# A change to a kernel

A Trainium2 kernel in raw Bass. Each change is traced through the code before it is run; then its result is given, and at the end why.

## The inputs

The reference program's inputs, by name, type and shape:

~~~text
x: float32 [64, 64, 256]
cond_1024: float32 [64, 256]
mask_Bx1x1xS_ff0: float32 [64, 1, 1, 64]
L0_cond_c_attn_w: float32 [256, 768]
L0_cond_c_attn_b: float32 [768]
L0_cond_c_proj_w: float32 [256, 256]
L0_cond_c_proj_b: float32 [256]
L0_cond_uk_w: float32 [256, 256]
L0_cond_uk_b: float32 [256]
L0_cond_uv_w: float32 [256, 256]
L0_cond_uv_b: float32 [256]
L0_attn_Wq: float32 [256, 256]
L0_attn_bq: float32 [256]
L0_attn_Wk: float32 [256, 256]
L0_attn_bk: float32 [256]
L0_attn_Wv: float32 [256, 256]
L0_attn_bv: float32 [256]
L0_attn_gamma: float32 [256]
L0_attn_beta: float32 [256]
L0_cond2_Wx: float32 [256, 1024]
L0_cond2_Wh: float32 [256, 1024]
L0_cond2_b: float32 [1024]
L0_ffn_w_gate: float32 [704, 256]
L0_ffn_w_up: float32 [704, 256]
L0_ffn_w_down: float32 [256, 704]
~~~

## The kernel

This version passes the check below. Parts that the changes do not touch are left out, as marked.

~~~python
from contextlib import ExitStack
import concourse.bass as bass
from concourse import mybir
from concourse.alu_op_type import AluOpType as ALU
F32 = mybir.dt.float32
F16 = mybir.dt.float16
BF16 = mybir.dt.bfloat16
ACT = mybir.ActivationFunctionType
AX = mybir.AxisListType
B = 64
S = 64
D = 256
# ... lines 13 to 15 left out
BLK = 16
P = 128
C = D // P
NT = B * S // P
# ... lines 20 to 27 left out
BIAS_C = sum(n for _, n, _ in BIASES)
W_A = 32.0
W_P = 32.0
W_L = 16.0
# ... lines 32 to 45 left out
class Tile:
    def __init__(self, loop, b):
        self.loop, self.b, self.parity = loop, b, b % 2
    def number(self):
        return self.b if self.loop is None else self.loop * 2 + self.b
    def pair(self):
        return self.b // 2 if self.loop is None else self.loop + self.b // 2
    def count(self, nth=1, per=1, back=0):
        c = per * (self.b - back) + nth
        return c if self.loop is None else self.loop * (2 * per) + c
    def pair_count(self, back=0):
        c = 16 * (self.b // 2 - back + 1)
        return c if self.loop is None else self.loop * 16 + c
def after(eng, sem, value):
    if isinstance(value, int) and value <= 0:
        return
    eng.wait_ge(sem, value)
def pipeline(eng, depth, step, first=4):
    last = NT - 2
    def at(n):
        step([Tile(None, n - k) if 0 <= n - k < NT else None for k in range(depth)])
    for n in range(first):
        at(n)
    with eng.Fori(0, (last - first) // 2) as loop:
        for odd in range(2):
            step([Tile(loop, first + odd - k) for k in range(depth)])
    for n in range(last, NT + depth - 1):
        at(n)
def blocks(t, n, p=P):
    return t[0:p, 0:n].rearrange("p (b k) -> p b k", k=BLK)
def spread(t, n, p=P):
    return t[0:p, 0:n // BLK, None].to_broadcast([p, n // BLK, BLK])
class Fp4:
    STEPS = 6
    SCALED = 4
    def __init__(self, sb, name, n, room=None, small=None):
        self.n = n
        self.amax, self.inverse = small or (sb(f"{name}_amax", [P, n // BLK]), sb(f"{name}_inverse", [P, n // BLK]))
        self.scale = sb(f"{name}_scale", [P, n // BLK])
        self.value, self.magnet = room or (sb(f"{name}_value", [P, n]), sb(f"{name}_magnet", [P, n], BF16))
    def magnitude(self, act, n):
        return act.activation(self.magnet[:, 0:n], self.value[:, 0:n], ACT.Abs, scale=MAGIC)
    def round(self, dve, src, n, work, count, magnet_ready, ready_count, steps=range(1, STEPS + 1)):
        v, mag = self.value[:, 0:n], self.magnet[:, 0:n]
        nb = n // BLK
        src = src.rearrange("p (b k) -> p b k", k=BLK)
        run = {
            1: lambda: dve.tensor_reduce(self.amax[:, 0:nb], src, AX.X, ALU.max, apply_absolute_value=True),
            2: lambda: dve.tensor_scalar(self.scale[:, 0:nb], self.amax[:, 0:nb], 1.0 / 6.0, 1e-12, ALU.mult, ALU.max),
            3: lambda: dve.reciprocal(self.inverse[:, 0:nb], self.scale[:, 0:nb]),
            4: lambda: dve.scalar_tensor_tensor(out=blocks(self.value, n), in0=src, scalar=NUDGE,
                                                in1=spread(self.inverse, n), op0=ALU.mult, op1=ALU.mult),
            5: lambda: dve.scalar_tensor_tensor(out=v, in0=mag, scalar=1.25 * MAGIC, in1=v, op0=ALU.max, op1=ALU.subtract),
            6: lambda: dve.scalar_tensor_tensor(out=v, in0=mag, scalar=1.25 * MAGIC, in1=v, op0=ALU.max, op1=ALU.subtract),
# ... lines 100 to 109 left out
def program(nc, ctx, inp, out):
# ... lines 111 to 114 left out
    def sem(name):
        return ctx.enter_context(nc.semaphore(name))
    pair01 = ctx.enter_context(nc.psum_tensor("bank01", [P, 2 * 512], F32))
    bank2 = ctx.enter_context(nc.psum_tensor("bank2", [P, 512], F32))
    bank = [pair01[:, 0:512], pair01[:, 512:1024], bank2[:, :]]
    wide = ctx.enter_context(nc.psum_tensor("bank345", [P, 3 * 512], F32))
    bank += [wide[:, 512 * i:512 * i + 512] for i in range(3)]
    pair67 = ctx.enter_context(nc.psum_tensor("bank67", [P, 2 * 512], F32))
    bank += [pair67[:, 0:512], pair67[:, 512:1024]]
    o_ps = [bank[4 + e][:, 0:2 * (HD + 1) * (H // 2)].rearrange("p (h m n) -> p h m n", m=2, n=HD + 1) for e in range(2)]
    o_wide = wide[:, 512:1536].rearrange("p (e n) -> p e n", e=2)
    o_part = lambda m, n: o_wide[:, :, 0:2 * (HD + 1) * (H // 2)].rearrange("p e (h m n) -> p e h m n", m=2, n=HD + 1)[:, :, :, m, 0:n]
# ... lines 127 to 133 stand in the diff
    x1_steps = x1_dram.rearrange("(b s) d -> s b d", s=S)
    out_steps = out.rearrange("b s d -> s b d")
    bias_dram = nc.dram_tensor("bias_rows", (3, 3 * D + 3 * D + G4), BF16, kind="Internal").ap()
    vimg_dram = nc.dram_tensor("image_values", (B, H * (HD + 1)), F32, kind="Internal").ap()
    vimg_sides = vimg_dram.rearrange("(n e) c -> e n c", e=2)
    ident = sb("ident", [P, P])
    ident16 = sb("ident16", [P, P], F16)
    head_mask = sb("head_mask", [P, P])
    head_col = sb("head_col", [P, P // HD])
    causal = sb("causal", [P, KEYS])
    ones_bf = sb("ones_bf", [96, P], BF16)
    neg_half = sb("neg_half", [P, 1])
# ... lines 146 to 172 left out
    x_in = sb("x_in", [P, C, 2 * P])
# ... lines 174 to 179 left out
    add_mask = sb("add_mask", [P, NT, KEYS])
# ... lines 181 to 187 left out
    onT16 = sb("onT16", [P, 2, D], F16)
# ... lines 189 to 191 left out
    k2 = sb("k2", [P, D])
    v2 = sb("v2", [P, C, P + 2])
# ... lines 194 to 206 left out
    x_res = sb("x_res", [P, 2, D])
# ... lines 208 to 216 left out
    lstm_bias_rows = x_in.rearrange("p c r -> p (c r)")
# ... lines 218 to 220 left out
    fp4_x = Fp4(sb, "x", D, small=(bank[2][:, 0:D // BLK], bank[2][:, D // BLK:2 * D // BLK]))
    fp4_h = Fp4(sb, "h", FF, (prob[:, :, :].rearrange("p h k -> p (h k)")[:, 0:FF],
                              qk16[:, :, :, :].rearrange("p h s d -> p (h s d)").bitcast(BF16)[:, 0:FF]), small=(wide[:, 2 * FF:2 * FF + FF // BLK], wide[:, 2 * FF + FF // BLK:2 * FF + 2 * FF // BLK]))
    xq = sb("xq", [P, D])
    xq_split = sb("xq_split", [P, 2, D], F16)
# ... lines 226 to 239 left out
    fp4_w = {k: Fp4(sb, f"w_{k}", FFC * D, (ffn_room[:, FFC * D * i:FFC * D * (i + 1)],
                                            hqT16[:, 0].rearrange("p a k n -> p (a k n)").bitcast(BF16)))
             for i, k in enumerate(FP4_JOBS)}
    names = """ident_zero v16_zero consts_pool consts_dve w_ps w_hi w_done bias_work bias_stored split_hi scaled_w ffn_ps ffn_hi ffn_done
        cond_ps img_ps img_work kimg_ps vimg_ready vimg_stored setup_done quant_w
        xT_hi xT_lo qk_ps qkv_ps qk_hi qk_again qk_split v_hi v_lo kimg_in
        mask_ready scores_ps masked max_ready shifted probs p_hi p_lo img_part pv_ps sp_passed pe_passed dve_passed
        o_copied o_seeded o_sums o_added o_norm onT_ps onT_hi onT_lo y_ps y_sb yT_ps yT_hi yT_lo q2_ps q2_sb kv2_ps k2_sb v2_sb
        kv_ps kv_masked ctx_ps den_ready den_inv ctx_div resid stats_ready mean_ready var_ready
        rstd_ready neg_ready offset_ready z_ready zg_ready xb_ready x1_ready x1_hi x1_lo x1T_in
        bias_in gates_ps sig_if sig_o tanh_g i_g cell_ready tanh_c h_ready h_hi h_lo
        hT_ps magnet_w magnet_x magnet_h up_sb quant_x xq_ready xq_hi xq_lo b_passed b_zero gate_ps up_ps gate_sig_ready gate_done hid_ready
        quant_h h_parts hq_hi hq_lo down_ps out_ready""".split()
    s = {name: sem(name) for name in names}
# ... lines 254 to 260 stand in the diff
    qkT_in = sem("qkT_in")
    pT_in = [sem(f"pT_in{e}") for e in range(2)]
    x1_loaded = [sem(f"x1_loaded{i}") for i in range(2)]
    out_stored = [sem(f"out_stored{i}") for i in range(2)]
    w_loaded = {k: sem(f"w_loaded_{k}") for k in ("img_b",) +
                ("attn", "proj", "wx", "wh", "wq", "wk", "wv", "uk", "uv", "gate", "up", "down", "small", "cond", "bias_cols", "lstm_rows",
                 "bias")}
    block = ctx.enter_context(nc.Block())
    rows = lambda w: w.rearrange("(c p) n -> p c n", p=P)
    JOBS = ["attn", "uk", "uv", "proj", "wq", "wk", "wv"]
    prob_room = prob[:, :, :].rearrange("p h k -> p (h k)")
# ... lines 272 to 275 left out
    for k in FP4_JOBS:
        raw_of[k] = fp4_w[k].value
    def raw(k, c, n):
        return raw_of[k][:, 0:c * n].rearrange("p (c n) -> p c n", c=c)
    def units(k):
# ... lines 281 to 284 left out
        if k in ("wq", "wk", "wv", "uk", "uv"):
# ... lines 286 to 291 left out
            else:
                at = D * ("wq", "wk", "wv").index(k)
                found.append((tr, ps, lin16[:, 0, :, at:at + D], lin16[:, 1, :, at:at + D], W_L))
# ... lines 295 to 328 left out
    def unit_source(eng, k, u, i_ps):
        if i_ps is None:
# ... lines 331 to 334 left out
    def ffn_units(t4, place):
        return FFN_AT.get((t4.b, place), []) if t4 and t4.loop is None else []
    FFN_AT = {(NT - 2, "outer"): range(0, 2), (NT - 2, "heads"): range(2, 4), (NT - 1, "outer"): range(4, 6),
              (NT - 1, "ctx"): range(6, 8), (NT - 1, "mean"): range(8, 10), (NT - 1, "end"): range(10, 12)}
    SCALE_AT = {1: "down", 3: "gate", 5: "up"}
    parts3 = ((0, 0), (0, 1), (1, 0))
    def mask_count(t):
        c = 32 * (t.b // 2 + 1)
        return c if t.loop is None else t.loop * 32 + c
    def hold(eng, sem, value, passed):
        if isinstance(value, int) and value <= 0:
            return
        eng.wait_ge(sem, value)
# ... lines 348 to 350 left out
    def out_count(t):
        c = 32 * (t.b // 2)
        return c if t.loop is None else t.loop * 32 + c
    def x_of(t):
        return x_in[:, :, P * t.parity:P * t.parity + P]
    def x_part(t, part):
        return xT16[:, t.parity, part, :].rearrange("p (c r) -> p c r", c=C)
    def lo_part(dve, dst, src, factor, high):
        return dve.scalar_tensor_tensor(out=dst, in0=src, scalar=factor, in1=high, op0=ALU.mult, op1=ALU.subtract)
    @block.sync
    def _(sp):
# ... lines 362 to 370 left out
        for (name, n, _), b in zip(BIASES, (attn_b, proj_b, bk, bv, lstm_b)):
# ... lines 372 to 383 left out
        sp.dma_start(x_in[:, :, :], x_cols_pairs[0]).then_inc(x_loaded, 16)
# ... lines 385 to 401 left out
                sp.dma_start(raw(k, FFC, D)[:, 0:FFC - 1, :],
                             w[0:P * (FFC - 1), :].rearrange("(c p) n -> p c n", p=P)).then_inc(w_loaded[k], 16)
                sp.dma_start(raw(k, FFC, D)[0:FFR, FFC - 1, :], w[P * (FFC - 1):FF, :]).then_inc(w_loaded[k], 16)
        def probs_turn(t, e):
            hold(sp, s["p_lo"], t.count(e + 1, 2), "sp_passed")
            hold(sp, s["pv_ps"], t.count(e + 1, 2, back=1), "sp_passed")
            r = slice(8 * e, 8 * e + 8)
            sp.dma_start_transpose(pT[:, r, :], p16[:, r].rearrange("p h i k -> p (h i k)")).then_inc(pT_in[e], 16)
        def image_values(t):
            hold(sp, s["img_part"], t.count(2, 2, back=2), "sp_passed")
            for b in range(2):
# ... lines 413 to 427 stand in the diff
                hold(sp, s["scores_ps"], t1.count(2, 2, back=1), "sp_passed")
                for b in range(2):
                    r = slice(64 * b, 64 * b + 64)
                    sp.dma_start_transpose(qkT[:, b, :, 0:S], qk16[r].rearrange("p h s d -> p (h s d)")).then_inc(qkT_in, 16)
                if t1.loop is None and t1.b == 0:
                    sp.wait_ge(s["vimg_ready"], 1)
                    sp.dma_start(vimg_dram, vimg_rows[:, :, :].rearrange("b h c -> b (h c)")).then_inc(s["vimg_stored"], 16)
# ... lines 435 to 448 stand in the diff
            sp.dma_start(lstm_bias_rows[B * h:B * h + B, :].rearrange("p (j u) -> p j u", j=4),
                         lstm_b.rearrange("(j h u) -> h j u", j=4, h=2)[h].partition_broadcast(B)).then_inc(w_loaded["lstm_rows"], 16)
        for q in range(2):
            sp.wait_ge(x1_stored[q], 16 * NT // 2)
        def step(tiles):
            _, t2, _, t4, t5 = tiles
            if t4:
                q = t4.parity
                after(sp, s["out_ready"], t4.count(back=2))
                if t4.loop is None and t4.b == 0:
                    sp.wait_ge(s["ffn_done"], len(ffn_plan))
                    sp.wait_ge(s["b_zero"], 1)
                for e in range(2):
                    sp.dma_start(x1_res[64 * e:64 * e + 64, q, :], x1_steps[t4.number() * 2 + e]).then_inc(x1_loaded[q], 16)
            if t2:
                hold(sp, s["xq_lo"], t2.count(), "b_passed")
                hold(sp, s["up_ps"], t2.count(back=1), "b_passed")
                for c in range(C):
                    sp.dma_start_transpose(xqT16[:, c, :, :].rearrange("p a (e b) -> p (a e) b", e=2),
                                           xq_split[64 * c:64 * c + 64, :, :].rearrange("p a n -> p (a n)")).then_inc(xqT_in, 16)
# ... lines 469 to 473 left out
            if t5:
                q = t5.parity
                sp.wait_ge(s["out_ready"], t5.count())
                for e in range(2):
                    sp.dma_start(out_steps[t5.number() * 2 + e], out_rows[64 * e:64 * e + 64, q, :]).then_inc(out_stored[q], 16)
        pipeline(sp, 5, step, first=6)
        for q in range(2):
            sp.wait_ge(out_stored[q], 16 * NT)
    @block.gpsimd
    def _(pool):
# ... lines 484 to 508 left out
        def shift(t, e):
            r = slice(8 * e, 8 * e + 8)
            pool.wait_ge(s["max_ready"], t.count(e + 1, 2))
            pool.tensor_tensor(prob[:, r, :], prob[:, r, :], row_max[:, r, None].to_broadcast([P, 8, KEYS]),
                               ALU.subtract).then_inc(s["shifted"], 1)
        def probs_lo(t, e):
            r = slice(8 * e, 8 * e + 8)
            pool.wait_ge(s["p_hi"], t.count(e + 1, 2))
            pool.tensor_tensor(p16[:, r, 1, :], prob[:, r, 0:S], p16[:, r, 0, :], ALU.subtract).then_inc(s["p_lo"], 1)
        def image_part(t, e):
            pool.wait_ge(s["probs"], t.count(e + 1, 2))
            if e == 0:
                pool.wait_ge(vimg_loaded, t.count(per=32, nth=32))
                after(pool, s["o_seeded"], t.count(back=2))
            weight = prob[:, 8 * e:8 * e + 8, S:KEYS].rearrange("p (s r) k -> p s r k", s=2)
            pool.tensor_tensor(halves(o_img[:, t.parity], e), halves(vimg_in[:, t.parity], e), weight.to_broadcast([P, 2, 4, HD + 1]),
                               ALU.mult).then_inc(s["img_part"], 1)
        def step(tiles):
            t1, t2, _, t4, t5 = tiles
            if t2:
                shift(t2, 0)
            if t1:
                after(pool, s["scores_ps"], t1.count(2, 2, back=1))
                pool.tensor_copy(qkT[:, :, H // 2:H, S:KEYS].rearrange("p b g o -> p g (b o)"),
                                 kimgT[:, :, bass.ds(t1.number() * 2, 2)]).then_inc(s["kimg_in"], 1)
            if t5:
                pool.wait_ge(s["mean_ready"], t5.count())
                after(pool, s["rstd_ready"], t5.count(back=1))
                after(pool, s["z_ready"], t5.count(back=1))
                pool.tensor_tensor(var_eps[:, :], mean_var[:, 1:2], eps_ln[:, :], ALU.add).then_inc(s["var_ready"], 1)
                pool.wait_ge(s["var_ready"], t5.count())
                pool.tensor_tensor(rstd[:, :], var_eps[:, :], neg_half[:, :], ALU.pow).then_inc(s["rstd_ready"], 1)
# ... lines 541 to 553 stand in the diff
                after(pool, x1_stored[t5.parity], t5.pair_count(back=1))
# ... lines 555 to 561 stand in the diff
                    k = SCALE_AT[t4.b]
                    f, n = FP4_JOBS.index(k), N_FP4[k]
                    pool.wait_ge(s["quant_w"], Fp4.STEPS * (f + 1))
                    pool.tensor_tensor(blocks(fp4_w[k].value, n), blocks(fp4_w[k].value, n), spread(fp4_w[k].scale, n),
                                       ALU.mult).then_inc(s["scaled_w"], 1)
                pool.wait_ge(s["ctx_div"], t4.count())
                pool.wait_ge(s["y_sb"], t4.count())
                after(pool, s["z_ready"], t4.count(back=1))
                pool.tensor_tensor(res_rows[:, :], ctx_rows[:, :], y_rows[:, t4.parity, :], ALU.add).then_inc(s["resid"], 1)
# ... lines 571 to 581 stand in the diff
                after(pool, s["hq_lo"], t4.count(back=1))
# ... lines 583 to 591 stand in the diff
                pool.wait_ge(s["h_parts"], t4.count(2, 2))
                after(pool, hqT_in[1], t4.count(per=16, nth=16, back=1))
                if t1:
                    pool.wait_ge(s["h_ready"], t1.count(2, 2))
                pool.tensor_tensor(blocks(hq_split[:, 1], FF), blocks(fp4_h.value, FF), spread(h_fine, FF),
                                   ALU.mult).then_inc(s["hq_lo"], 1)
        pipeline(pool, 4, step)
    @block.tensor
    def _(pe):
        pe.wait_ge(s["consts_pool"], 1)
        pe.wait_ge(w_loaded["cond"], 16)
        for c in range(C):
            last = pe.transpose(bank[6][:, B * c:B * c + B], cond_sb[:, P * c:P * c + P], ident[0:B, 0:B])
        last.then_inc(s["cond_ps"], 1)
        ps_units = [p for p in plan if p[3] is not None]
# ... lines 607 to 634 left out
        def bias(dst, name, lo, hi):
            pe.matmul(dst, ones_bf[:, :], bias_bf[name][:, lo:hi], start=True, stop=False, skip_group_check=True)
        def qk(t):
            pe.wait_ge(s["xT_lo"], t.count())
            if t.loop is None and t.b == 0:
# ... lines 640 to 645 left out
            product(bank[2], lambda a, c: xT16[:, t.parity, a, P * c:P * c + P], lambda b, c: attn16[:, b, c, 0:2 * D], False)\
                .then_inc(s["qk_ps"], 1)
        def v_twice(t, h):
# ... lines 649 to 652 left out
            for c in range(C):
                for a, b in parts3:
                    for copy in range(2):
                        last = pe.matmul(bank[3][64 * copy:64 * copy + 64, D * h:D * h + D],
                                         xT16[:, t.parity, a, P * c + 64 * h:P * c + 64 * h + 64], attn16[:, b, c, 2 * D:3 * D],
# ... lines 658 to 660 left out
        def scores(t, e):
            if e == 0:
                hold(pe, qkT_in, t.count(per=32, nth=32), "pe_passed")
# ... lines 664 to 672 left out
        def attend(t, e):
            pe.wait_ge(pT_in[e], t.count(per=16, nth=16))
# ... lines 675 to 677 left out
            for side in range(2):
                for r in range(4):
                    for b in range(2):
                        q = slice(64 * b, 64 * b + 64)
                        last = pe.matmul(o_ps[e][q, 2 * r + side, :, :], pT[:, 8 * e + 4 * side + r, q],
                                         v16[:, t.parity, b, :, 8 * e + 2 * r + side, 0:HD + 1], start=True, stop=True,
# ... lines 684 to 690 left out
        def project(t):
            pe.wait_ge(s["onT_lo"], t.count())
            bias(bank[6][:, 0:D], "proj", 0, D)
            product(bank[6][:, 0:D], lambda a, c: onT16[:, a, P * c:P * c + P], lambda b, c: proj16[:, b, c, :],
                    False).then_inc(s["y_ps"], 1)
# ... lines 696 to 702 left out
        def linear_kv(t):
            bias(bank[6], "kv2", 0, 2 * D)
            product(bank[6], lambda a, c: yT16[:, a, P * c:P * c + P], lambda b, c: lin16[:, b, c, D:3 * D],
                    False).then_inc(s["kv2_ps"], 1)
        def outer(t):
            for q in ("k2_sb", "v2_sb", "q2_sb"):
                pe.wait_ge(s[q], t.count())
            for m in range(C):
                for b in range(2):
                    r = slice(64 * b, 64 * b + 64)
                    last = pe.matmul(bank[7 - b][:, (P + 2) * m:(P + 2) * (m + 1)], k2[r, P * m:P * m + P], v2[r, m, :],
                                     start=True, stop=True, skip_group_check=True)
            last.then_inc(s["kv_ps"], 1)
# ... lines 716 to 724 left out
        def ffn_transpose(t4, place):
            for i in ffn_units(t4, place):
                if i == 0:
                    pe.wait_ge(s["scaled_w"], len(FP4_JOBS))
                    pe.wait_ge(s["o_norm"], NT)
# ... lines 730 to 745 left out
        def lstm_products(t, e, chunks=range(C)):
            at = t.number() * 2 + e
# ... lines 748 to 762 left out
        def step(tiles):
            t1, t2, t3, t4, t5 = tiles
# ... lines 765 to 779 left out
            if t3:
                if t2:
                    pe.wait_ge(s["masked"], t2.count(2, 2))
                rows_transpose(t3, bank[0], o_rows[:, :, :].rearrange("p h d -> p (h d)"), "o_norm", "onT_ps")
# ... lines 784 to 795 left out
            if t3:
                rows_transpose(t3, bank[6][:, D:2 * D], y_rows[:, t3.parity, :], "y_sb", "yT_ps")
# ... lines 798 to 807 left out
        def gate_up(t, part):
            if part == 0:
                pe.wait_ge(xqT_in, t.count(per=32, nth=32))
                after(pe, s["hid_ready"], t.count(back=1))
            if part == 2:
                after(pe, s["quant_h"], t.count(Fp4.SCALED, Fp4.STEPS, back=1))
# ... lines 814 to 818 left out
        def h_transpose(t, e):
            pe.wait_ge(s["h_ready"], t.count(e + 1, 2))
            pe.transpose(bank[6][:, P * e:P * e + P], h_rows[:, t.parity, e, :], ident[:, :]).then_inc(s["hT_ps"], 1)
        def down(t):
            dst = bank[7][:, 0:D]
            after(pe, s["out_ready"], t.count(back=1))
            for part, pairs in ((0, ((0, 0), (0, 1))), (1, ((1, 0),))):
                pe.wait_ge(hqT_in[part], t.count(per=16, nth=16))
                for k in range(FFC):
                    for a, m in pairs:
                        last = pe.matmul(dst, hqT16[:, t.parity, a, k, :], dn16[:, m, k, :], start=k == 0 and (a, m) == (0, 0),
                                         stop=k == FFC - 1 and a == 1, skip_group_check=True)
            last.then_inc(s["down_ps"], 1)
        pe.wait_ge(s["x1T_in"], 16 * NT)
        pe.wait_ge(s["ffn_done"], len(ffn_plan))
        lstm_products(Tile(None, 0), 0).then_inc(s["gates_ps"], 1)
        def step(tiles):
            t1, _, t3, _, t5 = tiles
# ... lines 837 to 851 left out
            if t1 and t1.b < NT - 1:
# ... lines 853 to 856 left out
            if t1 and t1.b < NT - 1:
                lstm_products(Tile(None, t1.b + 1), 0, [1])
        for n in range(NT + 4):
            step([Tile(None, n - k) if 0 <= n - k < NT else None for k in range(5)])
    @block.scalar
    def _(act):
        for k, u, i, i_ps in plan:
            src = unit_source(act, k, u, i_ps)
            if u[3] is None:
                continue
            act.activation(u[2], src, ACT.Copy, scale=u[4]).then_inc(s["w_hi"], 1)
        def split_hi(k, dst):
            loaded(act, k)
            act.activation(dst[:, 0], raw(k, C, G4), ACT.Copy).then_inc(s["split_hi"], 1)
        def magnet(k):
            act.wait_ge(s["quant_w"], FP4_JOBS.index(k) * Fp4.STEPS + Fp4.SCALED)
# ... lines 873 to 875 left out
        def chore(t, place):
            if t and t.loop is None and (t.b, place) in chores:
                chores[t.b, place]()
        def x_hi(t):
            act.wait_ge(x_loaded, t.pair_count())
            after(act, s["qkv_ps"], t.count(back=2))
            act.copy(x_part(t, 0), x_of(t)).then_inc(s["xT_hi"], 1)
        def hi(t, dst, src, ready, done, free=None):
            act.wait_ge(s[ready], t.count())
            if free:
                after(act, s[free], t.count(back=1))
            act.copy(dst, src).then_inc(s[done], 1)
        def exp(t, e):
            act.wait_ge(s["shifted"], t.count(e + 1, 2))
            r = slice(8 * e, 8 * e + 8)
            act.activation(prob[:, r, :], prob[:, r, :], ACT.Exp, scale=1.0 / SCORE).then_inc(s["probs"], 1)
        def probs_hi(t, e):
            r = slice(8 * e, 8 * e + 8)
            act.wait_ge(s["probs"], t.count(e + 1, 2))
            after(act, pT_in[e], t.count(per=16, nth=16, back=1))
            act.copy(p16[:, r, 0, :], prob[:, r, 0:S]).then_inc(s["p_hi"], 1)
        def ffn_hi(t4, *places):
            for i in [i for place in places for i in ffn_units(t4, place)]:
                act.wait_ge(s["ffn_ps"], i + 1)
                _, ps, dst, _, factor = ffn_plan[i]
                act.activation(dst, ps(bank[FFN_BANKS[i % len(FFN_BANKS)]]), ACT.Copy, scale=factor).then_inc(s["ffn_hi"], 1)
        def step(tiles):
            t1, t2, t3, t4, t5 = tiles
            if t1 and (t1.loop is not None or t1.b < NT - 1):
                x_hi(Tile(t1.loop, t1.b + 1))
            if t1:
                act.wait_ge(s["qk_ps"], t1.count())
                after(act, qkT_in, t1.count(per=32, nth=32, back=1))
# ... lines 909 to 912 left out
            chore(t1, 0)
            if t4:
                act.wait_ge(s["q2_ps"], t4.count())
                after(act, s["ctx_ps"], t4.count(back=1))
                for m in range(C):
                    last = act.activation(q2T[:, m, :], bank[7][:, D + P * m:D + P * m + P], ACT.Relu,
                                          bias=bq_sb[:, m:m + 1], scale=1.0 / W_L)
                last.then_inc(s["q2_sb"], 1)
            if t2:
                exp(t2, 0)
            if t3:
# ... lines 924 to 954 stand in the diff
                act.copy(v16[:, t1.parity, :, 0, :, 0:HD], bank[3].rearrange("p (b h d) -> p b h d", b=2, d=HD))\
                    .then_inc(s["v_hi"], 1)
            ffn_hi(t4, "heads", "ctx")
            chore(t1, 1)
            if t3:
                act.wait_ge(s["y_ps"], t3.count())
# ... lines 961 to 966 stand in the diff
                after(act, s["x1T_in"], t5.count(per=16, nth=16, back=1))
                act.copy(x1_split[:, 0, :], x1_rows[:, t5.parity, :]).then_inc(s["x1_hi"], 1)
            ffn_hi(t4, "mean")
            if t5:
                if not t4:
                    ffn_hi(t5, "end")
        x_hi(Tile(None, 0))
        pipeline(act, 5, step, first=10)
        act.activation(warm[:, :], eps_ln[:, :], ACT.Sigmoid)
        def lstm_gates(t, e):
            g = bank[e]
            act.wait_ge(s["gates_ps"], t.count(e + 1, 2))
            after(act, s["h_ready"], t.count(e, 2))
            act.activation(sig[:, 0:4 * B], g[:, 0:4 * B], ACT.Sigmoid).then_inc(s["sig_if"], 1)
            act.activation(tan_g[:, :], g[:, 6 * B:8 * B], ACT.Tanh).then_inc(s["tanh_g"], 1)
            act.activation(sig[:, 4 * B:6 * B], g[:, 4 * B:6 * B], ACT.Sigmoid).then_inc(s["sig_o"], 1)
        def lstm_tanh(t, e):
            act.wait_ge(s["cell_ready"], t.count(e + 1, 2))
            act.activation(tan_c[e], cell[:, :], ACT.Tanh).then_inc(s["tanh_c"], 1)
        def lstm_hi(t, e):
            act.wait_ge(s["hT_ps"], t.count(e + 1, 2))
            act.copy(h16[:, 0, :, :].rearrange("p c b -> p (c b)"), bank[6][:, P * e:P * e + P]).then_inc(s["h_hi"], 1)
        def lstm_bias(t, e):
            if t.loop is None and t.b == NT - 1:
                return
            if t.loop is None and t.b == 0 and e == 0:
                act.wait_ge(w_loaded["lstm_rows"], 16 * 2)
            act.wait_ge(s["h_ready"], t.count(e + 1, 2))
# ... lines 995 to 1005 stand in the diff
                fp4_x.magnitude(act, D).then_inc(s["magnet_x"], 1)
            if t1:
                lstm_hi(t1, 0)
            if t3:
                act.wait_ge(s["gate_ps"], t3.count())
                after(act, s["gate_done"], t3.count(back=1))
                act.activation(gate_sig[:, :], wide[:, 0:FF], ACT.Sigmoid, scale=1.0 / W_G).then_inc(s["gate_sig_ready"], 1)
            if t2:
                act.wait_ge(s["xq_ready"], t2.count())
                after(act, xqT_in, t2.count(per=32, nth=32, back=1))
                act.copy(xq_split[:, 0, :], xq[:, :]).then_inc(s["xq_hi"], 1)
            if t1:
                lstm_bias(t1, 0)
            if t1:
                lstm_gates(t1, 1)
# ... lines 1021 to 1025 left out
    def _(dve):
# ... lines 1027 to 1032 left out
        dve.memset(v2[:, :, P:P + 2], 1.0)
# ... lines 1034 to 1047 left out
        def image_rows():
# ... lines 1049 to 1054 left out
            dve.tensor_scalar(kimg16[:, :, 0, :], rows_of(0), W_A, None, ALU.mult)
            dve.tensor_scalar(kimg16[:, :, 2, :], rows_of(0), W_A, None, ALU.mult).then_inc(work, 1)
            dve.tensor_scalar(vimg_rows[:, :, 0:HD], rows_of(1), W_A, None, ALU.mult).then_inc(work, 1)
            dve.wait_ge(work, 4)
            dve.scalar_tensor_tensor(out=kimg16[:, :, 1, :], in0=rows_of(0), scalar=W_A, in1=kimg16[:, :, 0, :],
                                     op0=ALU.mult, op1=ALU.subtract).then_inc(work, 1)
# ... lines 1061 to 1063 left out
            dve.tensor_tensor(h16[:, 1, :, :], condT[:, :, :], h16[:, 0, :, :], ALU.subtract).then_inc(s["h_lo"], 1)
# ... lines 1065 to 1067 left out
        for (name, n, _), factor in zip(BIASES, (W_A, W_P, W_L, W_L, 1.0)):
            last = dve.tensor_scalar(bias_cols[:, at:at + n], bias_cols[:, at:at + n], factor, None, ALU.mult)
            at += n
        last.then_inc(work, 1)
        for i in range(3):
# ... lines 1073 to 1075 left out
            dve.tensor_tensor(bias_cols[:, :], bias_cols[:, :], bias_part[:, i, :], ALU.subtract).then_inc(work, 1)
# ... lines 1077 to 1079 left out
        for k, u, i, i_ps in plan:
            src = unit_source(dve, k, u, i_ps)
            if u[3] is None:
# ... lines 1083 to 1100 left out
        def weight_round(k, steps):
# ... lines 1102 to 1104 left out
            fp4_w[k].round(dve, raw_of[k][:, 0:n], n, s["quant_w"], lambda j: f * Fp4.STEPS + j, s["magnet_w"], f + 1, steps)
        def split_lo(k, dst, n):
            dve.wait_ge(s["split_hi"], n)
            dve.tensor_tensor(dst[:, 1], raw(k, C, G4), dst[:, 0], ALU.subtract)
# ... lines 1109 to 1117 left out
        def chore(t, half):
            if t and t.loop is None:
                for do in chores.get((t.b, half), []):
                    do()
        def lo(t, dst, src, high, ready, done):
            dve.wait_ge(s[ready], t.count())
            dve.tensor_tensor(dst, src, high, ALU.subtract).then_inc(s[done], 1)
        def x_lo(t):
            after(dve, s["qkv_ps"], t.count(back=2))
            lo(t, x_part(t, 1), x_of(t), x_part(t, 0), "xT_hi", "xT_lo")
        def masked(t, e):
            if e == 0 and t.loop is None and t.b == 0:
# ... lines 1130 to 1133 left out
            for side in range(2):
                at = 8 * e + 4 * side
                last = dve.tensor_tensor(prob[:, at:at + 4, :],
                                         bank[side][:, 0:4 * KEYS].rearrange("p (r k) -> p r k", k=KEYS),
                                         add_mask[:, bass.ds(t.number(), 1), :].to_broadcast([P, 4, KEYS]), ALU.add)
# ... lines 1139 to 1144 left out
        def passed(sem, value):
            hold(dve, sem, value, "dve_passed")
        def ffn_lo(t4, place):
            for i in ffn_units(t4, place):
                dve.wait_ge(s["ffn_hi"], i + 1)
                _, ps, high, dst, factor = ffn_plan[i]
                lo_part(dve, dst, ps(bank[FFN_BANKS[i % len(FFN_BANKS)]]), factor, high).then_inc(s["ffn_done"], 1)
        def step(tiles):
            t1, t2, t3, t4, t5, t6 = tiles
            ctx_ps = bank[7][:, 0:C * (P + P // HD)].rearrange("p (m n) -> p m n", m=C)
            if t1 and (t1.loop is not None or t1.b < NT - 1):
                x_lo(Tile(t1.loop, t1.b + 1))
# ... lines 1157 to 1159 left out
            if t1:
                dve.wait_ge(s["qk_hi"], t1.count())
                heads = bank[2].rearrange("p (h d) -> p h d", d=HD)
                dve.tensor_tensor(qk16[:, 0:H, 2, :], heads[:, 0:H, :], qk16[:, 0:H, 0, :], ALU.subtract)
                dve.tensor_tensor(qk16[:, H:, 1, :], heads[:, H:, :], qk16[:, H:, 0, :], ALU.subtract)\
# ... lines 1165 to 1174 left out
            if t6:
                dve.wait_ge(s["x1_hi"], t6.count())
                dve.tensor_tensor(x1_split[:, 1, :], x1_rows[:, t6.parity, :], x1_split[:, 0, :], ALU.subtract)\
                    .then_inc(s["x1_lo"], 1)
            if t3:
                dve.wait_ge(s["o_copied"], t3.count())
                dve.wait_ge(s["img_part"], t3.count(2, 2))
                dve.tensor_tensor(o_part(0, HD + 1), o_part(0, HD + 1), by_bank(o_img[:, t3.parity]), ALU.add)\
# ... lines 1183 to 1188 left out
                after(dve, s["onT_ps"], t3.count(back=1))
                dve.tensor_tensor(by_bank(o_rows[:, :, :]), o_part(0, HD),
                                  by_bank(o_rec[:, :, None].to_broadcast([P, H, HD])), ALU.mult).then_inc(s["o_norm"], 1)
            if t4:
                dve.wait_ge(s["kv_ps"], t4.count())
                for b in range(2):
                    ps = bank[7 - b][:, 0:C * (P + 2)].rearrange("p (m n) -> p m n", m=C)
                    dve.tensor_tensor(kv_bd[:, b, :, 0:P], ps[:, :, 0:P], head_mask[:, None, :].to_broadcast([P, C, P]), ALU.mult)
                    last = dve.tensor_tensor(kv_bd[:, b, :, P:], ps[:, :, P:P + 1].to_broadcast([P, C, P // HD]),
                                             head_col[:, None, :].to_broadcast([P, C, P // HD]), ALU.mult)
                last.then_inc(s["kv_masked"], 1)
            if t3:
                lo(t3, onT16[:, 1, :], bank[0][:, 0:D], onT16[:, 0, :], "onT_hi", "onT_lo")
            ffn_lo(t4, "outer")
            if t4:
# ... lines 1204 to 1210 left out
                for m in range(C):
                    r = den_rec[:, 8 * m:8 * m + 8, None].to_broadcast([P, 8, HD])
                    last = dve.tensor_tensor(ctx_rows[:, P * m:P * m + P].rearrange("p (h d) -> p h d", d=HD),
                                             ctx_ps[:, m, 0:P].rearrange("p (h d) -> p h d", d=HD), r, ALU.mult)
# ... lines 1215 to 1217 left out
            if t1:
                dve.wait_ge(s["v_hi"], t1.count())
                dve.tensor_tensor(v16[:, t1.parity, :, 1, :, 0:HD], bank[3].rearrange("p (b h d) -> p b h d", b=2, d=HD),
                                  v16[:, t1.parity, :, 0, :, 0:HD], ALU.subtract).then_inc(s["v_lo"], 1)
            if t1:
                if t1.loop is None and t1.b == 0:
                    dve.wait_ge(mask_loaded, 16 * 2)
                    dve.scalar_tensor_tensor(out=add_mask[:, :, 0:S], in0=add_mask[:, :, 0:S], scalar=SCORE,
                                             in1=causal[:, None, 0:S].to_broadcast([P, NT, S]), op0=ALU.mult, op1=ALU.add)\
# ... lines 1227 to 1242 left out
        def lstm_cell(t, e):
            n = t.count(e + 1, 2)
            dve.wait_ge(s["sig_if"], n)
            dve.tensor_tensor(fc[:, :], sig[:, 2 * B:4 * B], cell[:, :], ALU.mult)
            dve.wait_ge(s["tanh_g"], n)
            dve.tensor_tensor(ig[:, :], sig[:, 0:2 * B], tan_g[:, :], ALU.mult).then_inc(s["i_g"], 1)
            dve.wait_ge(s["i_g"], n)
            dve.tensor_tensor(cell[:, :], fc[:, :], ig[:, :], ALU.add).then_inc(s["cell_ready"], 1)
        def lstm_h(t, e):
# ... lines 1252 to 1254 left out
            dve.tensor_tensor(h_rows[:, t.parity, e, :], sig[:, 4 * B:6 * B], tan_c[e], ALU.mult).then_inc(s["h_ready"], 1)
        def lstm_lo(t, e):
            dve.wait_ge(s["h_hi"], t.count(e + 2, 2))
            dve.tensor_tensor(h16[:, 1, :, :].rearrange("p c b -> p (c b)"), bank[6][:, P * e:P * e + P],
                              h16[:, 0, :, :].rearrange("p c b -> p (c b)"), ALU.subtract).then_inc(s["h_lo"], 1)
        K = Fp4.STEPS
        def quant_h(t, steps):
            fp4_h.round(dve, hid[:, :], FF, s["quant_h"], lambda k: t.count(k, K), s["magnet_h"], t.count(), steps)
        def quant_x(t, steps):
            fp4_x.round(dve, h_rows[:, t.parity, :, :].rearrange("p e u -> p (e u)"), D, s["quant_x"], lambda k: t.count(k, K), s["magnet_x"], t.count(), steps)
        def store_rows(t):
            q = t.parity
# ... lines 1267 to 1269 left out
            dve.scalar_tensor_tensor(out=out_rows[:, q, :], in0=bank[7][:, 0:D], scalar=1.0 / W_D,
                                     in1=x1_res[:, q, :], op0=ALU.mult, op1=ALU.add).then_inc(s["out_ready"], 1)
        def step(tiles):
            t1, t2, t3, t4, t5 = tiles
            if t2:
                dve.wait_ge(s["h_ready"], t2.count(2, 2))
                after(dve, s["xq_ready"], t2.count(back=1))
                quant_x(t2, range(1, 4))
            if t1:
                lstm_cell(t1, 0)
            if t2:
                quant_x(t2, [4])
            if t1:
                lstm_h(t1, 0)
            if t4:
                quant_h(t4, [5])
            if t2:
                quant_x(t2, [5, 6])
            if t1:
                lstm_lo(t1, 0)
            if t4:
                quant_h(t4, [6])
            if t3:
# ... lines 1293 to 1306 stand in the diff
            if t3:
                dve.wait_ge(s["hid_ready"], t3.count())
                quant_h(t3, [1])
            if t1:
                lstm_lo(t1, 1)
            if t5:
                store_rows(t5)
            if t3:
                after(dve, s["h_parts"], t3.count(2, 2, back=1))
                quant_h(t3, [2, 3])
                after(dve, s["hq_lo"], t3.count(back=1))
# ... lines 1318 to 1333 left out
~~~

## The check

Each version is built for the chip and then run in the instruction-level simulator with its race detector on. The run must end, and the outputs must be finite and agree with the reference within bounds. A version can fail by a data race, a semaphore race, a deadlock, NaN or inf, wrong values, a read of memory that it has not written, or a refusal by the build. The simulator fills memory that was never written with NaN and refuses most reads of bytes that still belong to an earlier tile.

## Change 1, to the kernel above

~~~diff
--- before.py
+++ after.py
@@ -127,7 +127,7 @@
     o_total = o_wide[:, :, 0:2 * (HD + 1) * (H // 2)].rearrange("p e (h m n) -> p e h m n", m=2, n=HD + 1)[:, :, :, 0, HD]
     by_bank = lambda t: t.rearrange("p (e h) d -> p e h d", e=2)
     x_cols_pairs = x_columns.rearrange("(c p) (n r) -> n p c r", p=P, r=2 * P)
-    x_pairs = x.rearrange("b s d -> (b s) d").rearrange("(n j p) d -> n p j d", j=2, p=P)
+    x_rows_tiles = x.rearrange("b s d -> (b s) d").rearrange("(n p) d -> n p d", p=P)
     mask_sides = mask.rearrange("(n e) u v s -> e n (u v s)", e=2)
     x1_dram = nc.dram_tensor("x1_rows", (B * S, D), F32, kind="Internal").ap()
     x1_tiles = x1_dram.rearrange("(n p) d -> n p d", p=P)
@@ -254,7 +254,7 @@
     x_loaded = sem("x_loaded")
     mask_loaded = sem("mask_loaded")
     vimg_loaded = sem("vimg_loaded")
-    xres_loaded = sem("xres_loaded")
+    xres_loaded = [sem(f"xres_loaded{i}") for i in range(2)]
     hqT_in = [sem(f"hqT_in{i}") for i in range(2)]
     xqT_in = sem("xqT_in")
     x1_stored = [sem(f"x1_stored{i}") for i in range(2)]
@@ -413,15 +413,7 @@
                 sp.dma_start(vimg_in[64 * b:64 * b + 64, t.parity].rearrange("p h c -> p (h c)"),
                              vimg_sides[b][t.number()].partition_broadcast(S)).then_inc(vimg_loaded, 16)
         def step(tiles):
-            t1, t2, _, t4, _, t6 = tiles
-            if t1 and (t1.loop is not None or t1.b > 0):
-                image_values(t1)
-            if t4 and t4.parity == 0:
-                after(sp, s["xb_ready"], t4.count(back=1))
-                sp.dma_start(x_res[:, :, :], x_pairs[t4.pair()]).then_inc(xres_loaded, 16)
-            if t1 and t1.parity == 0 and (t1.loop is not None or t1.b < NT - 2):
-                sp.wait_ge(s["xT_lo"], t1.count(2))
-                sp.dma_start(x_in[:, :, :], x_cols_pairs[t1.pair() + 1]).then_inc(x_loaded, 16)
+            t1, t2, _, _, _, t6 = tiles
             if t1:
                 hold(sp, s["qk_again"], t1.count(), "sp_passed")
                 hold(sp, s["qk_split"], t1.count(), "sp_passed")
@@ -435,14 +427,18 @@
                     sp.wait_ge(s["vimg_stored"], 16)
                     image_values(t1)
                     late_loads()
+            if t2:
+                probs_turn(t2, 0)
             if t6:
                 hold(sp, s["x1_lo"], t6.count(), "sp_passed")
                 sp.dma_start_transpose(x1T_all[:, :, :, bass.ds(t6.number() * 2, 2), :].rearrange("p i c b s -> p (i c) (b s)"),
                                        x1_split[:, :, :].rearrange("p i d -> p (i d)")).then_inc(s["x1T_in"], 16)
+            if t2:
+                probs_turn(t2, 1)
+            if t6:
                 sp.dma_start(x1_tiles[t6.number()], x1_rows[:, t6.parity, :]).then_inc(x1_stored[t6.parity], 16)
-            if t2:
-                probs_turn(t2, 0)
-                probs_turn(t2, 1)
+            if t1 and (t1.loop is not None or t1.b > 0):
+                image_values(t1)
         pipeline(sp, 6, step, first=10)
         sp.wait_ge(s["xT_lo"], NT)
         for h in range(2):
@@ -541,13 +537,13 @@
             if t2:
                 image_part(t2, 0)
                 shift(t2, 1)
+            if t2:
+                probs_lo(t2, 0)
+                image_part(t2, 1)
+                probs_lo(t2, 1)
             if t5:
                 pool.wait_ge(s["z_ready"], t5.count())
                 pool.tensor_tensor(zg_rows[:, :], z_rows[:, :], gamma_sb[:, :], ALU.mult).then_inc(s["zg_ready"], 1)
-            if t2:
-                probs_lo(t2, 0)
-                image_part(t2, 1)
-                probs_lo(t2, 1)
             if t5:
                 pool.wait_ge(s["zg_ready"], t5.count())
                 pool.wait_ge(s["xb_ready"], t5.count())
@@ -555,7 +551,7 @@
                 after(pool, s["x1_lo"], t5.count(back=2))
                 pool.tensor_tensor(x1_rows[:, t5.parity, :], zg_rows[:, :], xb_rows[:, :], ALU.add).then_inc(s["x1_ready"], 1)
             if t4:
-                pool.wait_ge(xres_loaded, t4.pair_count())
+                pool.wait_ge(xres_loaded[t4.parity], t4.pair_count())
                 after(pool, s["x1_ready"], t4.count(back=1))
                 pool.tensor_tensor(xb_rows[:, :], x_res[:, t4.parity, :], beta_sb[:, :], ALU.add).then_inc(s["xb_ready"], 1)
                 if t4.loop is None and t4.b in SCALE_AT:
@@ -571,11 +567,6 @@
         pipeline(pool, 5, step, first=10)
         def step(tiles):
             t1, t2, _, t4 = tiles
-            if t2:
-                pool.wait_ge(s["quant_x"], t2.count(Fp4.STEPS, Fp4.STEPS))
-                after(pool, s["xq_lo"], t2.count(back=1))
-                pool.tensor_tensor(blocks(xq, D), blocks(fp4_x.value, D), spread(fp4_x.scale, D),
-                                   ALU.mult).then_inc(s["xq_ready"], 1)
             if t4:
                 pool.wait_ge(s["quant_h"], t4.count(2, Fp4.STEPS))
                 after(pool, s["hq_hi"], t4.count(back=1))
@@ -583,9 +574,13 @@
                 pool.tensor_tensor(h_coarse[:, :], fp4_h.scale[:, :], one_h[:, :], ALU.mult).then_inc(s["h_parts"], 1)
                 pool.wait_ge(s["h_parts"], t4.count(1, 2))
                 pool.tensor_tensor(h_fine[:, :], fp4_h.scale[:, :], h_coarse[:, :], ALU.subtract).then_inc(s["h_parts"], 1)
+            if t2:
+                pool.wait_ge(s["quant_x"], t2.count(Fp4.STEPS, Fp4.STEPS))
+                after(pool, s["xq_lo"], t2.count(back=1))
+                pool.tensor_tensor(blocks(xq, D), blocks(fp4_x.value, D), spread(fp4_x.scale, D),
+                                   ALU.mult).then_inc(s["xq_ready"], 1)
+            if t4:
                 pool.wait_ge(s["quant_h"], t4.count(Fp4.STEPS, Fp4.STEPS))
-                if t2:
-                    pool.wait_ge(s["xq_lo"], t2.count())
                 after(pool, hqT_in[0], t4.count(per=16, nth=16, back=1))
                 pool.tensor_tensor(blocks(hq_split[:, 0], FF), blocks(fp4_h.value, FF), spread(h_coarse, FF),
                                    ALU.mult).then_inc(s["hq_hi"], 1)
@@ -924,31 +919,31 @@
                 after(act, s["o_added"], t3.count(back=1))
                 act.wait_ge(s["pv_ps"], t3.count(2, 2))
                 act.copy(by_bank(o_sum[:, :, :]), o_part(1, HD)).then_inc(s["o_copied"], 1)
-            if t4:
-                act.wait_ge(s["kv2_ps"], t4.count())
-                after(act, s["kv_ps"], t4.count(back=1))
-                act.activation(k2[:, :], bank[6][:, 0:D], ACT.Relu, scale=1.0 / W_L).then_inc(s["k2_sb"], 1)
-                act.activation(v2[:, :, 0:P], bank[6][:, D:2 * D].rearrange("p (c n) -> p c n", c=C), ACT.Copy,
-                               scale=1.0 / W_L).then_inc(s["v2_sb"], 1)
+            if t2:
+                probs_hi(t2, 0)
             if t5:
                 act.wait_ge(s["mean_ready"], t5.count())
                 act.activation(neg_mean[:, :], mean_var[:, 0:1], ACT.Copy, scale=-1.0).then_inc(s["neg_ready"], 1)
                 act.wait_ge(s["neg_ready"], t5.count())
                 act.wait_ge(s["rstd_ready"], t5.count())
                 act.activation(offset[:, :], neg_mean[:, :], ACT.Copy, scale=rstd[:, 0:1]).then_inc(s["offset_ready"], 1)
+            if t4:
+                act.wait_ge(s["kv2_ps"], t4.count())
+                after(act, s["kv_ps"], t4.count(back=1))
+                act.activation(k2[:, :], bank[6][:, 0:D], ACT.Relu, scale=1.0 / W_L).then_inc(s["k2_sb"], 1)
+                act.activation(v2[:, :, 0:P], bank[6][:, D:2 * D].rearrange("p (c n) -> p c n", c=C), ACT.Copy,
+                               scale=1.0 / W_L).then_inc(s["v2_sb"], 1)
+            if t2:
+                exp(t2, 1)
+                probs_hi(t2, 1)
+            if t3:
+                hi(t3, onT16[:, 0, :], bank[0][:, 0:D], "onT_ps", "onT_hi", "y_ps")
+            if t5:
                 act.wait_ge(s["offset_ready"], t5.count())
                 after(act, s["zg_ready"], t5.count(back=1))
                 act.activation(z_rows[:, :], res_rows[:, :], ACT.Identity, bias=offset[:, 0:1], scale=rstd[:, 0:1])\
                     .then_inc(s["z_ready"], 1)
-            if t2:
-                probs_hi(t2, 0)
-            if t3:
-                hi(t3, onT16[:, 0, :], bank[0][:, 0:D], "onT_ps", "onT_hi", "y_ps")
-            if t2:
-                exp(t2, 1)
             ffn_hi(t4, "outer")
-            if t2:
-                probs_hi(t2, 1)
             if t1:
                 act.wait_ge(s["qkv_ps"], t1.count())
                 after(act, s["pv_ps"], t1.count(2, 2, back=2))
@@ -961,6 +956,13 @@
                 after(act, s["resid"], t3.count(back=2))
                 after(act, s["yT_ps"], t3.count(back=1))
                 act.activation(y_rows[:, t3.parity, :], bank[6][:, 0:D], ACT.Copy, scale=1.0 / W_P).then_inc(s["y_sb"], 1)
+            if t1 and t1.parity == 0 and (t1.loop is not None or t1.b < NT - 2):
+                act.wait_ge(s["xT_lo"], t1.count(2))
+                act.dma_start(x_in[:, :, :], x_cols_pairs[t1.pair() + 1]).then_inc(x_loaded, 16)
+            if t3:
+                after(act, s["xb_ready"], t3.count(back=2))
+                act.dma_start(x_res[:, t3.parity, :], x_rows_tiles[t3.number()]).then_inc(xres_loaded[t3.parity], 16)
+            if t3:
                 hi(t3, yT16[:, 0, :], bank[6][:, D:2 * D], "yT_ps", "yT_hi", "kv2_ps")
             if t5:
                 act.wait_ge(s["x1_ready"], t5.count())
@@ -995,11 +997,12 @@
             act.copy(bank[e], lstm_bias_rows).then_inc(s["bias_in"], 1)
         def step(tiles):
             t1, t2, t3, t4 = tiles
+            if t1:
+                lstm_gates(t1, 0)
             if t4:
                 act.wait_ge(s["quant_h"], t4.count(Fp4.SCALED, Fp4.STEPS))
                 fp4_h.magnitude(act, FF).then_inc(s["magnet_h"], 1)
             if t1:
-                lstm_gates(t1, 0)
                 lstm_tanh(t1, 0)
             if t2:
                 act.wait_ge(s["quant_x"], t2.count(Fp4.SCALED, Fp4.STEPS))
@@ -1293,14 +1296,13 @@
                 dve.wait_ge(s["gate_sig_ready"], t3.count())
                 dve.scalar_tensor_tensor(out=silu[:, :], in0=wide[:, 0:FF], scalar=1.0 / W_G, in1=gate_sig[:, :],
                                          op0=ALU.mult, op1=ALU.mult).then_inc(s["gate_done"], 1)
-            if t2:
-                dve.wait_ge(s["xq_hi"], t2.count())
-                dve.tensor_tensor(xq_split[:, 1, :], xq[:, :], xq_split[:, 0, :], ALU.subtract).then_inc(s["xq_lo"], 1)
-            if t3:
                 dve.wait_ge(s["up_ps"], t3.count())
                 dve.wait_ge(s["gate_done"], t3.count())
                 dve.scalar_tensor_tensor(out=hid[:, :], in0=wide[:, FF:2 * FF], scalar=1.0 / W_G, in1=silu[:, :],
                                          op0=ALU.mult, op1=ALU.mult).then_inc(s["hid_ready"], 1)
+            if t2:
+                dve.wait_ge(s["xq_hi"], t2.count())
+                dve.tensor_tensor(xq_split[:, 1, :], xq[:, :], xq_split[:, 0, :], ALU.subtract).then_inc(s["xq_lo"], 1)
             if t1:
                 lstm_cell(t1, 1)
                 lstm_h(t1, 1)
~~~

### Trace

1. Hunks in order.
- `x_pairs` becomes `x_rows_tiles`, one 128-row tile per index.
- `xres_loaded` becomes two semaphores, one per parity.
- SP step: the `x_res` and `x_in` loads go away; `image_values` moves to the end; `probs_turn(t2,0)` and `(t2,1)` go on either side of the `x1T_all` transpose, with the `x1_tiles` store after them.
- Pool, first phase: both `probs_lo` and `image_part(t2,1)` come before `zg_rows`; the `xb_rows` add waits on `xres_loaded[t4.parity]`.
- Pool, second phase: `xq` comes after `h_coarse`/`h_fine`; the wait on `xq_lo` before `hq_hi` is dropped.
- ACT, first phase: new order of `probs_hi`, neg/offset, `k2`/`v2`, `exp(t2,1)`, `onT16`, `z_rows`; two new DMAs into `x_in` and `x_res`.
- ACT, second phase: `lstm_gates(t1,0)` precedes `magnitude`.
- DVE: `hid` comes before `xq_lo`.

2. `x_in` on ACT. For t1.b=0, `act.wait_ge(s["xT_lo"], t1.count(2))` waits for 2. `x_lo` of tile 1 makes that count, and `lo` waits `xT_hi` first, so both the ACT copy and the DVE subtract of tiles 0 and 1 have finished with both halves. Pair 1 then lands and `x_loaded` goes 16 to 32; `x_hi` of tile 2 waits `pair_count()` = 32. Middle: loop 3, odd 0, b=10 gives tile 16, pair 8, load of pair 9. NT is 32, so the loop runs (30-10)/2 = 10 times; the last trip loads 14+1 = 15, and b=30 is barred by `t1.b < NT - 2`. Every pair is loaded once.

3. Can two increments of `x_loaded` be confused, now that SP makes the first and ACT the rest? The Trainium skill's DMA page warns that two DMAs in flight on one semaphore can satisfy a wait early. Here pair 1 is issued after `xT_lo` reached 2, which needs `x_loaded` at its full 16. Only one is ever in flight. SP later reuses `x_in` as `lstm_bias_rows` after `sp.wait_ge(s["xT_lo"], NT)`, which implies pair 15 landed and was read.

4. `x_res`. For t3 = tile b, ACT waits `xb_ready` at b-1, meaning the add of tile b-2 is done; that add read the same parity half. Tiles 0 and 1 skip the wait. `xres_loaded[q]` reaches 16*(b//2+1) with tile b, exactly `t4.pair_count()`; tile 31 gives 256 on semaphore 1. In the loop, t3 has b=8 or 9, `number()` is 2*loop+b, `pair_count()` is 16*loop+16*(b//2+1). The next increment on a parity follows the add that consumed the former one, so no race of increments. Shapes: `x_res[:, q, :]` is 128 by 256 and `x_rows_tiles[i]` is 128 by 256, F32 both; a plain copy from the ACT queue is legal HWDGE, and a transpose on SP beside an ordinary DMA needs nothing.

5. Does the `xb_ready` wait on ACT close a cycle? At ACT step n, t3 is tile n-2, so the wait names tile n-4. Pool adds it in its step n-1, after `zg_rows` of n-5, whose `z_ready` ACT gave in step n-1. Its load was issued in ACT step n-2. Nothing from ACT step n is needed. The `xT_lo` wait names tile n+1, whose `x_hi` opens the same ACT step and whose `x_lo` opens DVE step n. No cycle.

6. ACT reorder: is `exp(t2,1)` before the `onT16` copy a trap? It needs `shifted`, hence `max_ready` of e=1 from DVE. PE waits `s["masked"], t2.count(2, 2)` before the `onT` transpose, so the masking precedes `onT_ps`. The exact place of the max is in lines left out; the position fits. Pool reaches `shift(t2,1)` after `image_part(t2,0)`, which needs `exp(t2,0)`, issued early, and the values loaded in SP step n-1.

7. `k2`/`v2` now follow the wait for `mean_ready` of tile n-4. Would DVE need `kv_ps` of n-3 first? The stats lines are left out. Pool waits the same `mean_ready` ahead of `shift(t2,1)` in its step, and ffn place "mean" belongs to t4. This is consistent but not fully visible.

8. `z_rows` later: does `offset` or `rstd` get overwritten too soon? Pool writes `rstd` after `z_ready` back=1; ACT waits that `rstd_ready` before writing `offset`, so the former z has finished. `z_rows` itself waits `zg_ready` back=1. `res_rows` is rewritten only after `z_ready`. Bank 6: `project` waits `onT_lo`, which follows the `onT16` copy, itself still behind the `k2`/`v2` reads on the FIFO ACT queue; `outer` also waits `k2_sb` and `v2_sb`. Closed.

9. Pool first phase. `probs_lo(t2,0)` waits `p_hi`, which ACT makes before z; `image_part(t2,1)` waits `exp(t2,1)`, also before z; then `zg_rows` waits z. ACT's z waits nothing made later by Pool in that step: `onT_ps` of n-2 rests on `o_norm`, whose `img_part` is Pool step n-1. `zg_rows` is overwritten only after `x1_ready` was waited on in the former `xb_rows` turn.

10. SP. `probs_turn(t2,0)` of tile n-1 waits `p_lo`, Pool step n before t5. Pool's t5 part waits `x1_stored` of tile n-6, stored in SP step n-1. The transpose between waits `x1_lo` of tile n-5, whose `x1_hi` ACT made in step n-1. `x1_hi` of n-4 wants `x1T_in` of n-5, late in ACT step n, after both `probs_hi`. `image_values` of tile n waits `img_part` of n-2, Pool step n-1, and its reader is Pool step n+1. All transposes stay on SP, one stream. No cycle.

11. Second phase, Pool. `h_parts` waits `quant_h` 2 of t4, a DVE product of step n-1 by `quant_h(t3, [2, 3])`. Then `xq` waits `quant_x` 6, before DVE needs `xq_hi`. Dropped `xq_lo` wait: what did it protect? `xq` is rewritten only after `xq_lo` back=1, still present, and `hq_hi` writes `hq_split`, guarded by `hqT_in[0]`. No access loses its order.

12. DVE `hid` first: `up_ps(t3)` needs `xqT_in` of t3, SP's former step, and PE's step has no t2. `h_ready` of (t1,1) was behind `hid` already. `xq_lo` of t2 waits ACT's `xq_hi`, which follows `gate_sig`, given before `hid`. SP's transposes for t2 then wait both. `gate_done` is still waited before `silu` is read.

13. ACT `lstm_gates(t1,0)` first: `gates_ps` comes from the opening of PE's step (for tile 0, from before PE's steps), `h_ready` at 2*b from the former DVE step. `magnitude` waits `quant_h` 4, and DVE step 5 waits `magnet_h`, after `lstm_cell(t1,0)` and `lstm_h(t1,0)`; `lstm_tanh` stays behind `magnitude` as before. The call for step 4 of `quant_h` is left out, evidently with t3.

14. Weighing. Nothing fails in the printed lines. The riskiest new access is ACT's DMA into `x_res[:, t3.parity, :]`, closed by `after(act, s["xb_ready"], t3.count(back=2))`; the `x_in` one is closed by the `xT_lo` wait. The residual risk is a deadlock from the ACT order against DVE lines not printed (step 7). The forecast is a pass.

Verdict before the run: it passes the check (chance of passing: 86 in 100).

### Result

The version passed the check.

## Why change 1 passed

A near version failed with a semaphore race:

~~~text
SemaphoreRace: Activation (I-7262) increments semaphore 219:xres_loaded from 16 to 32 and is not ordered after Pool (I-871)'s wait for it >= 16, which can be met by Activation (I-7222) (incremented it to 16) and also by this update: on hardware the wait may pass after either.
~~~

From that version to this one:

~~~diff
--- before.py
+++ after.py
@@ -128,5 +128,5 @@
     by_bank = lambda t: t.rearrange("p (e h) d -> p e h d", e=2)
     x_cols_pairs = x_columns.rearrange("(c p) (n r) -> n p c r", p=P, r=2 * P)
-    x_pairs = x.rearrange("b s d -> (b s) d").rearrange("(n j p) d -> n p j d", j=2, p=P)
+    x_rows_tiles = x.rearrange("b s d -> (b s) d").rearrange("(n p) d -> n p d", p=P)
     mask_sides = mask.rearrange("(n e) u v s -> e n (u v s)", e=2)
     x1_dram = nc.dram_tensor("x1_rows", (B * S, D), F32, kind="Internal").ap()
@@ -255,5 +255,5 @@
     mask_loaded = sem("mask_loaded")
     vimg_loaded = sem("vimg_loaded")
-    xres_loaded = sem("xres_loaded")
+    xres_loaded = [sem(f"xres_loaded{i}") for i in range(2)]
     hqT_in = [sem(f"hqT_in{i}") for i in range(2)]
     xqT_in = sem("xqT_in")
@@ -552,5 +552,5 @@
                 pool.tensor_tensor(x1_rows[:, t5.parity, :], zg_rows[:, :], xb_rows[:, :], ALU.add).then_inc(s["x1_ready"], 1)
             if t4:
-                pool.wait_ge(xres_loaded, t4.count(per=16, nth=16))
+                pool.wait_ge(xres_loaded[t4.parity], t4.pair_count())
                 after(pool, s["x1_ready"], t4.count(back=1))
                 pool.tensor_tensor(xb_rows[:, :], x_res[:, t4.parity, :], beta_sb[:, :], ALU.add).then_inc(s["xb_ready"], 1)
@@ -960,10 +960,7 @@
                 act.wait_ge(s["xT_lo"], t1.count(2))
                 act.dma_start(x_in[:, :, :], x_cols_pairs[t1.pair() + 1]).then_inc(x_loaded, 16)
-            if t3 and t3.parity == 0:
+            if t3:
                 after(act, s["xb_ready"], t3.count(back=2))
-                act.dma_start(x_res[:, t3.parity:t3.parity + 1, :], x_pairs[t3.pair()][:, 0:1]).then_inc(xres_loaded, 16)
-            if t3 and t3.parity == 1:
-                after(act, s["xb_ready"], t3.count(back=2))
-                act.dma_start(x_res[:, t3.parity:t3.parity + 1, :], x_pairs[t3.pair()][:, 1:2]).then_inc(xres_loaded, 16)
+                act.dma_start(x_res[:, t3.parity, :], x_rows_tiles[t3.number()]).then_inc(xres_loaded[t3.parity], 16)
             if t3:
                 hi(t3, yT16[:, 0, :], bank[6][:, D:2 * D], "yT_ps", "yT_hi", "kv2_ps")
~~~

The likeliest break is the `x_res` load, now issued per tile from ACT. `after(act, s["xb_ready"], t3.count(back=2))` gives -1 for tile 0 and 0 for tile 1, and `after` then emits no wait. So those two loads may be in flight together.

In the near version both raised the one `xres_loaded`, and Pool waited for `t4.count(per=16, nth=16)`, which is 16 for tile 0. The message names I-7222, raising it to 16, and I-7262, from 16 to 32, as updates that can each meet Pool I-871's wait. They are likely the loads of tiles 0 and 1. The rule behind the message, for DMA increments: an increment that a wait did not count must be ordered after that wait, or after the increments that the wait counted. The Trainium skill's DMA page gives the chip's reason: a later DMA's early engine completions can fill the count while the earlier data is still landing.

This version raises `xres_loaded[t3.parity]`, and Pool waits for `t4.pair_count()`. Tile 1 counts on semaphore 1. Tile 2 is the next on semaphore 0, and its `xb_ready` wait is 1. Pool's add for tile 0 makes that 1, after Pool's own wait for 16. The same `xb_ready` wait keeps each half of `x_res` until it has been read.

The trace in hindsight. The forecast was right. Step 4 decided it: "The next increment on a parity follows the add that consumed the former one". Its numbers recount: tile b waits for b-1, and tile 31 brings semaphore 1 to 256.



Step 6 (the place of the row maximum), step 7 (the statistics behind `mean_ready`) and step 13 (where step 4 of `quant_h` is called) rested partly on left-out lines. The pass settles step 7's doubt about a deadlock for the simulator; a run on a chip is not run.

To carry over. When one DMA for two tiles becomes one DMA per tile, check whether a second load can be issued both before the first has completed and before the consumer's wait for the first has passed; if so, give each buffer half its own semaphore, and order its next load after the read of that half.
